# Edge path reworked to two-bank PSUM tensors, one semaphore step per unit, and later message and segment stages

A Trainium2 kernel in raw Bass, reviewed for correctness before it was run.

## The reference

~~~python
import numpy as np
import jax
import jax.numpy as jnp
def _softmax(x, axis=-1):
    return jax.nn.softmax(x, axis=axis)
def _gelu(x):
    return jax.nn.gelu(x, approximate=True)
def _silu(x):
    return jax.nn.silu(x)
def _sigmoid(x):
    return jax.nn.sigmoid(x)
def _layernorm(x, axis=-1, eps=1e-05):
    m = jnp.mean(x, axis=axis, keepdims=True)
    v = jnp.var(x, axis=axis, keepdims=True)
    return (x - m) / jnp.sqrt(v + eps)
def _scatter_add(tgt, idx, src, axis=0):
    return tgt.at[idx].add(src)
def _segment_sum(src, seg, n):
    return jax.ops.segment_sum(src, seg, n)
kernel_name = 'mk_gnn_preln_d1_gnn_r8_3109e3'
def setup_inputs(seed: int=0):
    np.random.seed(seed)
    _w = jnp.asarray
    def _rec_inputs():
        import jax
        import jax.numpy as jnp
        _gk = jax.random.key(seed)
        x = -0.0003713 + 1 * jax.random.normal(jax.random.fold_in(_gk, 1), (6250, 256), jnp.float32)
        _s = jax.random.randint(jax.random.fold_in(_gk, 2), (100000,), 0, 6250, jnp.int32)
        _d = jax.random.randint(jax.random.fold_in(_gk, 3), (100000,), 0, 6250, jnp.int32)
        _loop = jnp.arange(6250, dtype=jnp.int32)
        src = jnp.concatenate([_s, _d, _loop])
        dst = jnp.concatenate([_d, _s, _loop])
        _o = jnp.argsort(dst, stable=True)
        src = src[_o]
        dst = dst[_o]
        edge_attr_65 = 0.000166551 + 1.00014 * jax.random.normal(jax.random.fold_in(_gk, 11), (206250, 65), jnp.float32)
        return (x, src, dst, edge_attr_65)
    x, src, dst, edge_attr_65 = _rec_inputs()
    def _L0_gnn_setup():
        import jax, jax.numpy as jnp
        import numpy as np
        N_NODES = 6250
        N_EDGES = 100000
        D = 256
        F_EDGE = 64
        LN_EPS = 1e-05
        key = jax.random.key(seed)
        ks = jax.random.split(key, 12)
        s = 0.05
        return {'x': jax.random.normal(ks[0], (N_NODES, D), jnp.float32), 'edge_index': jax.random.randint(ks[1], (2, N_EDGES), 0, N_NODES, jnp.int64), 'edge_attr': jax.random.normal(ks[2], (N_EDGES, F_EDGE + 1), jnp.float32), 'W_e1': jax.random.normal(ks[3], (D, F_EDGE), jnp.float32) * s, 'b_e1': jnp.zeros((D,), jnp.float32), 'W_e2': jax.random.normal(ks[4], (D, D), jnp.float32) * s, 'b_e2': jnp.zeros((D,), jnp.float32), 'W_le': jax.random.normal(ks[5], (D, D), jnp.float32) * s, 'b_le': jnp.zeros((D,), jnp.float32), 'W_g1': jax.random.normal(ks[6], (D, D), jnp.float32) * s, 'b_g1': jnp.zeros((D,), jnp.float32), 'ln_g': jnp.ones((D,), jnp.float32), 'ln_b': jnp.zeros((D,), jnp.float32), 'W_g2': jax.random.normal(ks[7], (D, D), jnp.float32) * s, 'b_g2': jnp.zeros((D,), jnp.float32)}
    _L0_gnn_all = _L0_gnn_setup()
    _L0_gnn_in = {k: v for k, v in _L0_gnn_all.items() if k in ('W_e1', 'b_e1', 'W_e2', 'b_e2', 'W_le', 'b_le', 'W_g1', 'b_g1', 'ln_g', 'ln_b', 'W_g2', 'b_g2')}
    del _L0_gnn_all
    return {'x': x, 'src': src, 'dst': dst, 'edge_attr_65': edge_attr_65, 'L0_gnn_W_e1': _L0_gnn_in['W_e1'], 'L0_gnn_b_e1': _L0_gnn_in['b_e1'], 'L0_gnn_W_e2': _L0_gnn_in['W_e2'], 'L0_gnn_b_e2': _L0_gnn_in['b_e2'], 'L0_gnn_W_le': _L0_gnn_in['W_le'], 'L0_gnn_b_le': _L0_gnn_in['b_le'], 'L0_gnn_W_g1': _L0_gnn_in['W_g1'], 'L0_gnn_b_g1': _L0_gnn_in['b_g1'], 'L0_gnn_ln_g': _L0_gnn_in['ln_g'], 'L0_gnn_ln_b': _L0_gnn_in['ln_b'], 'L0_gnn_W_g2': _L0_gnn_in['W_g2'], 'L0_gnn_b_g2': _L0_gnn_in['b_g2']}
def reference(x, src, dst, edge_attr_65, L0_gnn_W_e1, L0_gnn_b_e1, L0_gnn_W_e2, L0_gnn_b_e2, L0_gnn_W_le, L0_gnn_b_le, L0_gnn_W_g1, L0_gnn_b_g1, L0_gnn_ln_g, L0_gnn_ln_b, L0_gnn_W_g2, L0_gnn_b_g2):
    import jax
    import jax.numpy as jnp
    def _L0_gnn_ref(x, edge_index, edge_attr, W_e1, b_e1, W_e2, b_e2, W_le, b_le, W_g1, b_g1, ln_g, ln_b, W_g2, b_g2):
        import jax, jax.numpy as jnp
        import numpy as np
        N_NODES = 6250
        N_EDGES = 100000
        D = 256
        F_EDGE = 64
        LN_EPS = 1e-05
        polarity = jnp.clip(edge_attr[:, 0:1], 0.0, 1.0)
        raw = edge_attr[:, 1:]
        e = jax.nn.relu(raw @ W_e1.T + b_e1) @ W_e2.T + b_e2
        gated = e * (polarity + 0.01)
        edge_emb = gated @ W_le.T + b_le
        src, dst = (edge_index[0], edge_index[1])
        msg = jax.nn.relu(x[src] + edge_emb)
        aggr = jax.ops.segment_sum(msg, dst, num_segments=x.shape[0])
        h = (x + aggr) @ W_g1.T + b_g1
        mu = jnp.mean(h, axis=-1, keepdims=True)
        var = jnp.mean(jnp.square(h - mu), axis=-1, keepdims=True)
        hn = (h - mu) * jax.lax.rsqrt(var + LN_EPS) * ln_g + ln_b
        return jax.nn.relu(hn) @ W_g2.T + b_g2
    edge_index = jnp.stack([src, dst])
    h = jnp.maximum(_layernorm(x, axis=-1), 0.0)
    x = x + _L0_gnn_ref(h, edge_index, edge_attr_65, L0_gnn_W_e1, L0_gnn_b_e1, L0_gnn_W_e2, L0_gnn_b_e2, L0_gnn_W_le, L0_gnn_b_le, L0_gnn_W_g1, L0_gnn_b_g1, L0_gnn_ln_g, L0_gnn_ln_b, L0_gnn_W_g2, L0_gnn_b_g2)
    return x
_drawn_inputs = setup_inputs
def setup_inputs(seed=0):
    import zlib
    import numpy as np
    out = dict(_drawn_inputs(seed))
    spreads = {'L0_gnn_b_e1': (0.0, 2.0),
     'L0_gnn_b_e2': (0.0, 0.445),
     'L0_gnn_b_le': (0.0, 0.1),
     'L0_gnn_b_g1': (0.0, 2.0),
     'L0_gnn_ln_g': (1.0, 0.2),
     'L0_gnn_ln_b': (0.0, 0.1),
     'L0_gnn_b_g2': (0.0, 0.1)}
    factors = {'edge_attr_65': 4.079, 'L0_gnn_W_e1': 4.893}
    for name, (base, spread) in spreads.items():
        noise = np.random.default_rng([zlib.crc32(name.encode()), seed]).standard_normal(out[name].shape)
        drawn = base * np.exp(spread * noise) if base else spread * noise
        out[name] = jnp.asarray(drawn.astype(out[name].dtype))
    for name, factor in factors.items():
        out[name] = (out[name] * factor).astype(out[name].dtype)
    return out
~~~

## The kernel before

This version passed the check below.

Parts that the change does not touch are left out, as marked.

~~~python
import concourse.bass as bass
from concourse import mybir
from contextlib import ExitStack
F32 = mybir.dt.float32
F32R = mybir.dt.float32r
I32 = mybir.dt.int32
ALU = mybir.AluOpType
ACT = mybir.ActivationFunctionType
AX = mybir.AxisListType
N = 6250
E = 206250
D = 256
F = 64
EPS = 1e-05
P = 128
NT = 49
NP = NT * P
LAST = N - (NT - 1) * P
ST = 125
NS = E // ST
TILES = (E + P - 1) // P
FULL = E // P
TAIL = E - FULL * P
UNITS = TILES // 4
GU = 7
GROUPS = (UNITS + GU - 1) // GU
GE = GU * 4 * P
TOP = NP - P
NR = 3
NX = 4
NM = 4
AHEAD = 5
FUSE = 8
SPLIT = 9
GATES = (4, 5, 7, 9)
OWN = 5
NODE_GROUPS = [(4 * g, min(4, NT - 4 * g)) for g in range((NT + 3) // 4)]
def gnn(nc, x, src, dst, src_m, dst_m, pol_m, pol, first, attrT, W_e1T, b_e1, b_e1r, W_e2, b_e2, W_leT, b_le,
        W_g1T, b_g1, ln_g, ln_b, W_g2T, b_g2, out):
    ctx = ExitStack()
    with ctx:
        tables = nc.dram_tensor("gather_table", [NP, D], F32, kind="Internal").ap()
        aggd = nc.dram_tensor("aggregate_table", [NP + P, D], F32, kind="Internal").ap()
        def sb(name, shape, dt=F32, c=ctx):
            return c.enter_context(nc.sbuf_tensor(name, shape, dt))
        def sem(name, c=ctx):
            return c.enter_context(nc.semaphore(name))
        bank = [ctx.enter_context(nc.psum_tensor(f"bank{i}", [P, 512], F32)) for i in range(8)]
        ident = sb("ident", [P, P])
        ones = sb("ones", [P, P])
        iota = sb("iota", [P, P])
        aggT = sb("aggT", [P, 2, NP])
        w1 = sb("w1", [P, D])
        w1r = sb("w1r", [P, 2, D], F32R)
        wcr = sb("wcr", [P, 2, 2, D], F32R)
        c2r = sb("c2r", [P, D], F32R)
        g1r = sb("g1r", [P, D], F32R)
        onr = sb("onr", [P, P], F32R)
        sidx = sb("sidx", [P, TILES], I32)
        slot = sb("slot", [P, TILES])
        gt = sb("gt", [P, TILES])
        base = sb("base", [P, GROUPS])
        base_i = sb("base_i", [1, GROUPS], I32)
        flag_i = sb("flag_i", [1, 1], I32)
        b1 = sb("b1", [P, 2])
# ... lines 66 to 71 left out
        wgr = sb("wgr", [P, 4, 2, D], F32R)
        st = sb("st", [P, NT, 6])
        mv = sb("mv", [P, NT, 2])
        rs = sb("rs", [P, NT])
        def setup(c):
            we2 = sb("we2", [P, 2, D], F32, c)
# ... lines 78 to 85 left out
            dst_i = sb("dst_i", [P, TILES], I32, c)
            first_i = sb("first_i", [P, GROUPS], I32, c)
            low2 = sb("low2", [P, 4], F32, c)
            bad = sb("bad", [P, 1], F32, c)
# ... lines 90 to 99 left out
            loads = [
                (w1[0:F, :], W_e1T), (w1[F:P, :], W_e1T),
                (btmp[64:65, :], b_e1r[None, :]), (btmp[96:97, :], b_e1r[None, :]),
                (b1[:, :], b_e1),
                (we2[:, :, :], W_e2.rearrange("(k p) n -> p k n", p=P)),
                (be2[:, :], b_e2),
                (wle[:, :, :], W_leT.rearrange("(k p) n -> p k n", p=P)),
                (wg1[:, :, :], W_g1T.rearrange("(k p) n -> p k n", p=P)),
                (bg1[:, :], b_g1[None, :]),
                (lng[:, :], ln_g),
                (lnb[:, :], ln_b),
# ... lines 111 to 126 left out
            def gpsimd(eng):
                eng.memset(dst_i[:, FULL:TILES], 0).then_inc(s_z, 1)
                eng.memset(sidx[:, FULL:TILES], 0).then_inc(s_z, 1)
                eng.memset(gt[:, FULL:TILES], 0.0).then_inc(s_z, 1)
                eng.memset(ones[:, :], 1.0).then_inc(s_m, 1)
                eng.memset(onr[:, :].bitcast(F32), 1.0).then_inc(s_m, 1)
                eng.memset(c2r[:, :].bitcast(F32), 0.0).then_inc(s_m, 1)
                eng.memset(g1r[:, :].bitcast(F32), 0.0).then_inc(s_m, 1)
                eng.memset(w1r[:, 1, :].bitcast(F32), 0.0).then_inc(s_m, 1)
                eng.iota(iota_i[:, :], pattern=[[1, P]], base=0, channel_multiplier=0).then_inc(s_io, 1)
                eng.wait_ge(s_z, 3)
                eng.wait_ge(s_m, 5)
                eng.wait_ge(s_io, 1)
                eng.memset(m2[64:P, :, :].bitcast(F32), 0.0).then_inc(r_m2, 1)
                eng.wait_ge(r_m2, 1)
                eng.memset(m2[64:65, :, :].bitcast(F32), 1.0).then_inc(r_m2, 1)
                eng.wait_ge(r_m2, 2)
                eng.memset(m2[96:97, :, :].bitcast(F32), 1.0).then_inc(r_m2, 1)
                eng.wait_ge(r_m2, 3)
            def gates(eng):
                eng.wait_ge(s_i, 16 * len(edges))
                for i, (c0, c1) in enumerate([(0, TILES // 2), (TILES // 2, TILES)]):
                    eng.tensor_scalar(gt[:, c0:c1], gt[:, c0:c1], 0.0, 1.0, ALU.max, ALU.min).then_inc(s_g, 1)
                    yield
                    eng.wait_ge(s_g, i + 1)
# ... lines 152 to 163 left out
            def count_bad(eng):
                eng.wait_ge(s_bad, 1)
                eng.wait_ge(s_m, 5)
                eng.matmul(bank[2][0:1, 0:1], bad[:, 0:1], ones[:, 0:1], start=True, stop=True).then_inc(s_f, 1)
            def vector(eng):
                n = [0]
# ... lines 170 to 198 left out
                link(eng.tensor_scalar(low2[:, 1:4:2], low2[:, 1:4:2], float(1 - P), None, ALU.is_lt))
                eng.tensor_reduce(bad[:, 0:1], low2[:, :], axis=AX.X, op=ALU.max).then_inc(s_bad, 1)
                yield
                eng.wait_ge(s_w, 16 * len(loads))
# ... lines 203 to 233 left out
        def nodes(c, tag, s_o):
# ... lines 235 to 237 left out
            G = len(NODE_GROUPS)
# ... lines 239 to 251 left out
            s_id = sem(f"s_id{tag}", c)
            def loads(eng, between=None):
                for g, (t, n) in enumerate(NODE_GROUPS[:-1]):
                    eng.dma_start(x_sb[:, t:t + n, :],
                                  x[t * P:(t + n) * P, :].rearrange("(t p) d -> p t d", p=P)).then_inc(s_x[g], 16)
                    if g == 0:
                        eng.dma_start(ble[:, :], b_le[None, :].broadcast_to([P, D])).then_inc(s_bl, 16)
                    if g == AHEAD and between is not None:
                        between(eng)
                eng.wait_ge(s_z, 1)
                eng.dma_start(x_sb[0:LAST, NT - 1, :], x[(NT - 1) * P:N, :]).then_inc(s_x[-1], 16)
            def stores(eng):
                for g, (t, n) in enumerate(NODE_GROUPS):
# ... lines 265 to 268 left out
            def vector(eng):
                eng.memset(x_sb[96:P, NT - 1, :], 0.0).then_inc(s_z, 1)
                for s in range(G + 1):
                    if s < G:
# ... lines 273 to 281 left out
                        eng.wait_ge(s_ag, s + 1)
                        eng.tensor_scalar(rs[:, t:t + n], mv[:, t:t + n, 1], EPS, None, ALU.add).then_inc(s_ep, 1)
                    if s >= 1:
                        t, n = NODE_GROUPS[s - 1]
# ... lines 286 to 288 left out
                        eng.scalar_tensor_tensor(out=nb[:, t:t + n], in0=mv[:, t:t + n, 0], scalar=-1.0,
                                                 in1=rs[:, t:t + n], op0=ALU.mult, op1=ALU.mult).then_inc(s_n, 1)
                    yield s
            def scalar(eng):
# ... lines 293 to 303 left out
                for g, (t, n) in enumerate(NODE_GROUPS):
# ... lines 305 to 310 left out
                    for j in range(n):
                        last = eng.activation(h[:, g % 2, j, :], x_sb[:, t + j, :], ACT.Relu,
                                              bias=nb[:, t + j:t + j + 1], scale=rs[:, t + j:t + j + 1])
                    last.then_inc(s_h, 1)
                    if g >= 1:
# ... lines 316 to 318 left out
            def gpsimd(eng):
# ... lines 320 to 324 left out
                for g, (t, n) in enumerate(NODE_GROUPS):
                    eng.wait_ge(s_h, g + 1)
                    eng.tensor_tensor(x_sb[:, t:t + n, :], h[:, g % 2, 0:n, :],
                                      ble[:, :].rearrange("p (a d) -> p a d", a=1).broadcast_to([P, n, D]),
                                      ALU.add).then_inc(s_hb, 1)
                    yield g
            def tensor(eng):
                eng.wait_ge(s_id, 2)
                for g, (t, n) in enumerate(NODE_GROUPS):
# ... lines 334 to 336 left out
                    for j in range(n):
                        for k in range(2):
                            last = eng.transpose(bank[4 + 2 * (g % 2) + k][:, j * P:j * P + P],
                                                 h[:, g % 2, j, k * P:k * P + P], ident[:, :])
                    last.then_inc(s_t, 1)
                    yield g
            return {"loads": loads, "stores": stores, "vector": vector, "scalar": scalar, "gpsimd": gpsimd,
                    "tensor": tensor}
        s_oa = sem("s_oa")
# ... lines 346 to 348 left out
        r_rl = sem("r_rl")
        r_cp = [sem(f"r_cp{i}") for i in range(NM)]
        r_l1 = sem("r_l1")
        early = ExitStack()
        raw = sb("raw", [F, NR, 1024], F32, early)
        m1 = sb("m1", [P, NM, 512], F32R, early)
        m2 = sb("m2", [P, NM, 512], F32R, early)
        def part(u):
            return raw[:, (u // 2) % NR, 512 * (u % 2):512 * (u % 2) + 512]
        def loaded(eng, u):
            eng.wait_ge(r_load[(u // 2) % NR], 16 * ((u // 2) // NR + 1))
        def load_raw(eng, n):
            w = min(1024, E - 1024 * n)
            eng.dma_start(raw[:, n % NR, 0:w], attrT[1:1 + F, 1024 * n:1024 * n + w]).then_inc(r_load[n % NR], 16)
        def raw_high(eng, u):
            loaded(eng, u)
            if u >= NM:
                eng.wait_ge(r_l1, 2 * (u - NM) + 2)
            eng.copy(m1[0:F, u % NM, :], part(u)).then_inc(r_rh, 1)
        def raw_low(eng, u):
            loaded(eng, u)
            eng.wait_ge(r_rh, u + 1)
            eng.tensor_tensor(m1[F:P, u % NM, :], part(u), m1[0:F, u % NM, :].bitcast(F32),
                              ALU.subtract).then_inc(r_rl, 1)
        def second(eng, u):
            eng.wait_ge(r_rh, u + 1)
            eng.dma_start(m2[0:F, u % NM, :].bitcast(F32), m1[0:F, u % NM, :].bitcast(F32)).then_inc(r_cp[u % NM], 16)
        def prepare():
            with ExitStack() as c:
                b = nodes(c, "a", s_oa)
                a = setup(c)
                block = c.enter_context(nc.Block())
                @block.sync
                def _(eng):
# ... lines 383 to 397 left out
                def _(eng):
                    a["gpsimd"](eng)
                    gates = a["gates"](eng)
                    for g in b["gpsimd"](eng):
                        if g in GATES:
                            next(gates, None)
                    for _ in gates:
                        pass
# ... lines 406 to 412 left out
                def _(eng):
                    own = a["vector"](eng)
                    for step in b["vector"](eng):
                        if step >= OWN:
                            next(own, None)
                    for _ in own:
                        pass
                    for u in range(3):
                        raw_low(eng, u)
        def nodes_again():
            with ExitStack() as c:
                s_ob = sem("s_ob", c)
                b = nodes(c, "b", s_ob)
                block = c.enter_context(nc.Block())
                @block.sync
                def _(eng):
# ... lines 429 to 439 left out
                        pass
                @block.tensor
                def _(eng):
                    for _ in b["tensor"](eng):
                        pass
                @block.vector
                def _(eng):
                    for _ in b["vector"](eng):
                        pass
        def edge_path():
            with ExitStack() as c:
                hx = sb("hx", [P, NX, 4, D], F32, c)
                mhl = sb("mhl", [P, 2, 4, 2, D], F32R, c)
                mh = mhl[:, :, :, 0, :]
                ml = mhl[:, :, :, 1, :]
                agw = sb("agw", [P, 2, D], F32, c)
                sb("still_stored", [P, NT * D - (NX * 4 + 2 * 4 + 2 * 4 + 2) * D], F32, c)
                hh = sb("hh", [P, 2, 2, 512], F32R, c)
                hl = sb("hl", [P, 2, 2, 512], F32R, c)
                oh = sb("oh", [P, 3, 4, P], F32R, c)
                away = sb("away", [P, 2, 4, P], F32, c)
                r_hx = [sem(f"r_hx{i}", c) for i in range(NX)]
                r_hh = sem("r_hh", c)
                r_hl = sem("r_hl", c)
                r_l2 = sem("r_l2", c)
                r_t = sem("r_t", c)
                r_mh = sem("r_mh", c)
                r_ml = sem("r_ml", c)
                r_oh = sem("r_oh", c)
                r_aw = sem("r_aw", c)
                r_sg = sem("r_sg", c)
                r_ev = sem("r_ev", c)
                r_su = sem("r_su", c)
                r_tr = sem("r_tr", c)
                r_ad = sem("r_ad", c)
                LA = [bank[0], bank[1]]
                LB = [bank[2], bank[3], bank[4], bank[5]]
                SG = [bank[6], bank[7]]
                block = c.enter_context(nc.Block())
                @block.sync
                def _(eng):
                    for n in range(NR, (UNITS + 1) // 2):
                        for u in range(max(3, 2 * (n - NR)), 2 * (n - NR) + 2):
                            second(eng, u)
                        eng.wait_ge(r_rl, 2 * (n - NR) + 2)
                        load_raw(eng, n)
                    for u in range(2 * ((UNITS + 1) // 2 - NR), UNITS):
                        second(eng, u)
                @block.gpsimd
                def _(eng):
                    eng.wait_ge(s_oa, 16 * len(NODE_GROUPS))
                    for u in range(UNITS):
                        if u >= NX:
                            eng.wait_ge(r_t, 2 * (u - NX) + 2)
                        for j in range(4):
                            t = 4 * u + j
                            eng.indirect_dma_start(out=hx[:, u % NX, j, :], out_offset=None, in_=tables,
                                                   in_offset=bass.IndirectOffsetOnAxis(ap=sidx[:, t:t + 1], axis=0)
                                                   ).then_inc(r_hx[u % NX], 16)
                @block.scalar
                def _(eng):
                    def hidden_high(u):
                        if u >= 2:
                            eng.wait_ge(r_l2, 2 * (u - 2) + 2)
                        for k in range(2):
                            eng.wait_ge(r_l1, 2 * u + k + 1)
                            eng.activation(hh[:, u % 2, k, :], LA[k][:, :], ACT.Relu).then_inc(r_hh, 1)
                    def message_high(u, q):
                        if u >= 2:
                            eng.wait_ge(r_sg, u - 1)
                        eng.wait_ge(r_t, 2 * u + q + 1)
                        eng.activation(mh[:, u % 2, 2 * q:2 * q + 2, :],
                                       LB[(2 * u + q) % 4][:, :].rearrange("p (j n) -> p j n", j=2),
                                       ACT.Relu).then_inc(r_mh, 1)
                    def onehot(u):
                        if u >= 2:
                            eng.wait_ge(r_oh, u - 1)
                        for j in range(4):
                            t = 4 * u + j
                            last = eng.activation(away[:, u % 2, j, :], iota[:, :], ACT.Abs, bias=slot[:, t:t + 1])
                        last.then_inc(r_aw, 1)
                    def onehot_end(u):
                        eng.wait_ge(r_aw, u + 1)
                        if u >= 3:
                            eng.wait_ge(r_sg, u - 2)
                        eng.activation(oh[:, u % 3, :, :], away[:, u % 2, :, :], ACT.Relu, bias=1.0,
                                       scale=-1.0).then_inc(r_oh, 1)
                    def window_out(g):
                        eng.wait_ge(r_sg, min(GU * g + GU, UNITS))
                        if g >= 2:
                            eng.wait_ge(r_tr, g - 1)
                        eng.copy(agw[:, g % 2, :], SG[g % 2][:, 0:D]).then_inc(r_ev, 1)
                    hidden_high(0)
                    onehot(0)
                    onehot_end(0)
                    for u in range(UNITS):
                        if u + 1 < UNITS:
                            hidden_high(u + 1)
                        if u >= 1:
                            onehot_end(u)
                        if u + 3 < UNITS:
                            raw_high(eng, u + 3)
                        if u + 1 < UNITS:
                            onehot(u + 1)
                        message_high(u, 0)
                        message_high(u, 1)
                        if u % GU == 0 and u >= GU:
                            window_out(u // GU - 1)
                    window_out(GROUPS - 1)
                @block.vector
                def _(eng):
                    def hidden_low(u):
                        if u >= 2:
                            eng.wait_ge(r_l2, 2 * (u - 2) + 2)
                        for k in range(2):
                            eng.wait_ge(r_hh, 2 * u + k + 1)
                            eng.scalar_tensor_tensor(out=hl[:, u % 2, k, :], in0=LA[k][:, :], scalar=0.0,
                                                     in1=hh[:, u % 2, k, :].bitcast(F32),
                                                     op0=ALU.max, op1=ALU.subtract).then_inc(r_hl, 1)
                    def total(u):
                        eng.wait_ge(r_hx[u % NX], 64 * (u // NX + 1))
                        for q in range(2):
                            eng.wait_ge(r_l2, 2 * u + q + 1)
                            for j in range(2):
                                t = 4 * u + 2 * q + j
                                b = LB[(2 * u + q) % 4][:, D * j:D * j + D]
                                last = eng.scalar_tensor_tensor(out=b, in0=b, scalar=gt[:, t:t + 1],
                                                                in1=hx[:, u % NX, 2 * q + j, :],
                                                                op0=ALU.mult, op1=ALU.add)
                            last.then_inc(r_t, 1)
                    def message_low(u):
                        if u >= 2:
                            eng.wait_ge(r_sg, u - 1)
                        for q in range(2):
                            eng.wait_ge(r_mh, 2 * u + q + 1)
                            eng.scalar_tensor_tensor(out=ml[:, u % 2, 2 * q:2 * q + 2, :],
                                                     in0=LB[(2 * u + q) % 4][:, :].rearrange("p (j n) -> p j n", j=2),
                                                     scalar=0.0,
                                                     in1=mh[:, u % 2, 2 * q:2 * q + 2, :].bitcast(F32),
                                                     op0=ALU.max, op1=ALU.subtract).then_inc(r_ml, 1)
                    def window_sum(g):
                        eng.wait_ge(r_ev, g + 1)
                        eng.tensor_tensor(agw[:, g % 2, :], agw[:, g % 2, :], SG[g % 2][:, D:2 * D],
                                          ALU.add).then_inc(r_su, 1)
                    def window_add(g):
                        b0 = eng.value_load(base_i[0:1, g:g + 1], min_val=0, max_val=TOP)
                        eng.wait_ge(r_tr, g + 1)
                        if g >= 1:
                            eng.wait_ge(r_ad, g)
                        to = aggT[:, :, bass.ds(b0, P)]
                        eng.tensor_tensor(to, to, SG[g % 2][:, 0:2 * P].rearrange("p (k n) -> p k n", k=2),
                                          ALU.add).then_inc(r_ad, 1)
                    hidden_low(0)
                    for u in range(UNITS):
                        if u + 1 < UNITS:
                            hidden_low(u + 1)
                        if u % GU == 1 and u >= GU:
                            window_sum(u // GU - 1)
                        total(u)
                        if u + 3 < UNITS:
                            raw_low(eng, u + 3)
                        message_low(u)
                        if u % GU == 2 and u >= GU:
                            window_add(u // GU - 1)
                    if (UNITS - 1) % GU < 1:
                        window_sum(GROUPS - 2)
                    if (UNITS - 1) % GU < 2:
                        window_add(GROUPS - 2)
                    window_sum(GROUPS - 1)
                    window_add(GROUPS - 1)
                @block.tensor
                def _(eng):
                    c2w = c2r[:, :].rearrange("p (a n) -> p a n", a=1).broadcast_to([P, 2, D])
                    def first_layer(u):
                        eng.wait_ge(r_rl, u + 1)
                        eng.wait_ge(r_cp[u % NM], 16 * (u // NM + 1))
                        if u == 0:
                            eng.wait_ge(r_m2, 3)
                        for k in range(2):
                            if u >= 1:
                                eng.wait_ge(r_hl, 2 * (u - 1) + k + 1)
                            eng.matmul(LA[k][:, :], w1r[:, 0, k * P:k * P + P], m1[:, u % NM, :], start=True, stop=False)
                            eng.matmul(LA[k][:, :], w1r[:, 1, k * P:k * P + P], m2[:, u % NM, :],
                                       start=False, stop=True).then_inc(r_l1, 1)
                    def second_layer(u):
                        eng.wait_ge(r_hh, 2 * u + 2)
                        eng.wait_ge(r_hl, 2 * u + 2)
                        for q in range(2):
                            if u >= 2:
                                eng.wait_ge(r_ml, 2 * (u - 2) + q + 1)
                            eng.matmul(LB[(2 * u + q) % 4][:, :], onr[:, :], c2w, start=True, stop=False)
                            for j in range(2):
                                o = LB[(2 * u + q) % 4][:, D * j:D * j + D]
                                e0 = (2 * q + j) * P
                                for k in range(2):
                                    eng.matmul(o, hh[:, u % 2, k, e0:e0 + P], wcr[:, 0, k, :], start=False, stop=False)
                                    eng.matmul(o, hh[:, u % 2, k, e0:e0 + P], wcr[:, 1, k, :], start=False, stop=False)
                                    last = eng.matmul(o, hl[:, u % 2, k, e0:e0 + P], wcr[:, 0, k, :],
                                                      start=False, stop=(j == 1 and k == 1))
                            last.then_inc(r_l2, 1)
                    def segment(u):
                        g = u // GU
                        eng.wait_ge(r_ml, 2 * u + 2)
                        eng.wait_ge(r_oh, u + 1)
                        if u % GU == 0 and g >= 2:
                            eng.wait_ge(r_ad, g - 1)
                        ends = u % GU == GU - 1 or u == UNITS - 1
                        for j in range(4):
                            last = eng.matmul(SG[g % 2][:, :], oh[:, u % 3, j, :], mhl[:, u % 2, j, :, :],
                                              start=(u % GU == 0 and j == 0), stop=(ends and j == 3))
                        last.then_inc(r_sg, 1)
                    def window_turn(g):
                        eng.wait_ge(r_su, g + 1)
                        for k in range(2):
                            last = eng.transpose(SG[g % 2][:, k * P:k * P + P], agw[:, g % 2, k * P:k * P + P], ident[:, :])
                        last.then_inc(r_tr, 1)
                    first_layer(0)
                    for u in range(UNITS):
                        if u + 1 < UNITS:
                            first_layer(u + 1)
                        second_layer(u)
                        if u >= 1:
                            segment(u - 1)
                        if u % GU == 1 and u >= GU:
                            window_turn(u // GU - 1)
                    if (UNITS - 1) % GU < 1:
                        window_turn(GROUPS - 2)
                    segment(UNITS - 1)
                    window_turn(GROUPS - 1)
        def general_path(tag):
            with ExitStack() as c:
                zz = sb(f"zz{tag}", [P, 2, D], F32, c)
                raw = sb(f"raw{tag}", [F, ST], F32, c)
                pl = sb(f"pol{tag}", [ST, 1], F32, c)
                gate = sb(f"gate{tag}", [ST, 1], F32, c)
                si = sb(f"si{tag}", [ST, 1], I32, c)
                di = sb(f"di{tag}", [ST, 1], I32, c)
                dbi = sb(f"dbi{tag}", [ST, ST], I32, c)
                df = sb(f"df{tag}", [ST, 1], F32, c)
                dbf = sb(f"dbf{tag}", [ST, ST], F32, c)
# ... lines 680 to 688 left out
                ti = sb(f"ti{tag}", [ST, 1], I32, c)
                hx = sb(f"hx{tag}", [ST, D], F32, c)
                hid = sb(f"hid{tag}", [P, 2, ST], F32, c)
                msg = sb(f"msg{tag}", [ST, D], F32, c)
# ... lines 693 to 698 left out
                with nc.Block() as block:
# ... lines 700 to 712 left out
                    def _(eng):
                        eng.wait_ge(s0, 1)
                        for t in range(0, NT + 1, 2):
                            eng.dma_start(aggd[t * P:(t + 2) * P, :].rearrange("(t p) d -> p t d", p=P),
                                          zz[:, :, :]).then_inc(s3, 16)
                        eng.wait_ge(s3, 16 * len(range(0, NT + 1, 2)))
                sl = sem(f"s_l{tag}", c)
                sg = sem(f"s_ga{tag}", c)
# ... lines 721 to 729 left out
                with nc.Fori(0, NS) as i:
# ... lines 731 to 741 left out
                    with nc.Block() as block:
                        @block.sync
                        def _(eng):
                            e0 = i * ST
                            eng.dma_start(raw[:, :], attrT[1:1 + F, bass.ds(e0, ST)]).then_inc(sl, 16)
                            eng.dma_start(pl[:, :], pol[bass.ds(e0, ST)][:, None]).then_inc(sl, 16)
                            eng.dma_start(si[:, :], src[bass.ds(e0, ST)][:, None]).then_inc(sl, 16)
                            eng.dma_start(di[:, :], dst[bass.ds(e0, ST)][:, None]).then_inc(sl, 16)
                            eng.dma_start(dbi[:, :], dst[bass.ds(e0, ST)][None, :].broadcast_to([ST, ST])).then_inc(sl, 16)
                        @block.gpsimd
                        def _(eng):
# ... lines 753 to 756 left out
                            eng.indirect_dma_start(out=aggd,
                                                   out_offset=bass.IndirectOffsetOnAxis(ap=ti[:, 0:1], axis=0),
                                                   in_=ssum[:, :], in_offset=None, compute_op=ALU.add).then_inc(s_sc, 16)
                            eng.wait_ge(s_sc, 16)
                        @block.tensor
                        def _(eng):
# ... lines 763 to 767 left out
                            for k in range(2):
                                eng.matmul(bank[2][0:ST, 0:D], hid[:, k, :], wc[:, k, :], start=(k == 0), stop=False)
                            eng.matmul(bank[2][0:ST, 0:D], ones[0:1, 0:ST], c2[:, :], start=False, stop=True).then_inc(s_l2, 1)
                            eng.wait_ge(s_ms, 1)
                            eng.matmul(bank[3][0:ST, 0:D], eq[:, :], msr[:, :], start=True, stop=True).then_inc(s_sum, 1)
                        @block.scalar
                        def _(eng):
# ... lines 775 to 779 left out
                        def _(eng):
# ... lines 781 to 799 left out
                            link(eng.scalar_tensor_tensor(out=msg[:, :], in0=bank[2][0:ST, 0:D], scalar=gate[:, 0:1],
                                                          in1=hx[:, :], op0=ALU.mult, op1=ALU.add))
                            eng.tensor_scalar(msr[:, :], msg[:, :], 0.0, None, ALU.max).then_inc(s_ms, 1)
                            eng.wait_ge(s_sum, 1)
                            eng.tensor_copy(ssum[:, :], bank[3][0:ST, 0:D]).then_inc(s_ss, 1)
                ag = sb(f"ag{tag}", [P, 2, D], F32, c)
                s_al = [sem(f"s_al{tag}{i}", c) for i in range(2)]
                s_at = sem(f"s_at{tag}", c)
                s_ad = sem(f"s_ad{tag}", c)
                with nc.Block() as block:
# ... lines 810 to 825 left out
                    def _(eng):
                        for t in range(NT):
                            eng.wait_ge(s_at, t + 1)
                            to = aggT[:, :, t * P:(t + 1) * P]
                            eng.tensor_tensor(to, bank[t % 2][:, 0:2 * P].rearrange("p (k n) -> p k n", k=2), to,
                                              ALU.add).then_inc(s_ad, 1)
        def node_update():
            with ExitStack() as c:
                G = len(NODE_GROUPS)
# ... lines 835 to 868 left out
                def _(eng):
# ... lines 870 to 872 left out
                    eng.wait_ge(u_z, 1)
                    eng.dma_start(x_sb[0:LAST, NT - 1, :], x[(NT - 1) * P:N, :]).then_inc(u_x[-1], 16)
                    for g, (t, n) in enumerate(NODE_GROUPS):
                        eng.wait_ge(u_y, npairs(g + 1))
# ... lines 877 to 883 left out
                def _(eng):
                    for g, (t, n) in enumerate(NODE_GROUPS):
                        if g >= 2:
# ... lines 887 to 889 left out
                            eng.tensor_tensor(al[:, g % 2, :, 0:n * P], aggT[:, :, t * P:(t + n) * P],
                                              ah[:, g % 2, :, 0:n * P].bitcast(F32), ALU.subtract).then_inc(u_al, 1)
                        eng.wait_ge(u_x[g], 16)
                        eng.tensor_tensor(x_sb[:, t:t + n, :], x_sb[:, t:t + n, :],
                                          bg2[:, :].rearrange("p (a d) -> p a d", a=1).broadcast_to([P, n, D]),
                                          ALU.add).then_inc(u_xb, 1)
                @block.scalar
                def _(eng):
# ... lines 898 to 902 left out
                    def stash(g):
                        if g >= 4:
                            eng.wait_ge(u_t, g - 3)
                        for i, (p, j, m) in enumerate(pairs(g)):
                            eng.wait_ge(u_g1, npairs(g) + i + 1)
                            eng.copy(g1[:, g % 4, j:j + m, :],
                                     bank[p % 4][:, 0:m * D].rearrange("p (j d) -> p j d", j=m)).then_inc(u_cp, 1)
                    def root(g):
                        t, n = NODE_GROUPS[g]
# ... lines 912 to 938 left out
                def _(eng):
                    eng.memset(x_sb[96:P, NT - 1, :], 0.0).then_inc(u_z, 1)
                    for g, (t, n) in enumerate(NODE_GROUPS[:2]):
                        eng.wait_ge(u_ah, g + 1)
                        eng.tensor_tensor(al[:, g, :, :], aggT[:, :, t * P:(t + n) * P],
                                          ah[:, g, :, :].bitcast(F32), ALU.subtract).then_inc(u_al, 1)
                    def stats(g):
                        t, n = NODE_GROUPS[g]
# ... lines 947 to 951 left out
                    def moments(g):
# ... lines 953 to 957 left out
                        eng.wait_ge(u_ag, g + 1)
                        eng.tensor_scalar(rs[:, t:t + n], mv[:, t:t + n, 1], EPS, None, ALU.add).then_inc(u_ep, 1)
                    def norm(g):
                        t, n = NODE_GROUPS[g]
# ... lines 962 to 968 left out
                    def low(g):
                        n = NODE_GROUPS[g][1]
                        eng.wait_ge(u_rh, g + 1)
                        eng.tensor_tensor(rl[:, g % 3, :, 0:n * P], rt[:, g % 2, :, 0:n * P],
                                          rh[:, g % 3, :, 0:n * P].bitcast(F32), ALU.subtract).then_inc(u_rl, 1)
                    def finish(g):
                        t, n = NODE_GROUPS[g]
                        eng.wait_ge(u_xb, g + 1)
                        for i, (p, j, m) in enumerate(pairs(g)):
                            eng.wait_ge(u_g2, npairs(g) + i + 1)
                            eng.tensor_tensor(x_sb[:, t + j:t + j + m, :],
                                              bank[6 + p % 2][:, 0:m * D].rearrange("p (j d) -> p j d", j=m),
                                              x_sb[:, t + j:t + j + m, :], ALU.add).then_inc(u_y, 1)
                    for s in range(G + 6):
                        if 0 <= s - 6 < G:
# ... lines 984 to 1043 left out
def kernel(**inputs):
# ... lines 1045 to 1065 left out
    for name, a in data:
        a = _np.ascontiguousarray(a)
        arrays[f"in_{name}"] = a
        args.append(nc.dram_tensor(f"in_{name}", a.shape, _mybir.dt.from_np(a.dtype), kind="ExternalInput").ap())
    o = nc.dram_tensor("out_0", (N, D), _mybir.dt.float32, kind="ExternalOutput").ap()
# ... lines 1071 to 1074 left out
~~~

## The change

The change cuts instruction and semaphore overhead in the edge path. PSUM is allocated as four two-bank tensors, so one ScalarE or VectorE instruction covers a whole 512-edge unit where two were needed, and each stage signals once per unit. The message split moves one trip after the aggregation input is formed and the segment matmul two trips after the second layer, so engines wait less on each other. Message buffers grow to three slots and one-hot buffers to four, and window closing moves later to match.

~~~diff
--- before.py
+++ after.py
@@ -28,8 +28,10 @@
 TOP = NP - P
 NR = 3
 NX = 4
 NM = 4
+NS3 = 3
+NO = 4
 AHEAD = 5
 FUSE = 8
 SPLIT = 9
 GATES = (4, 5, 7, 9)
@@ -44,9 +46,10 @@
         def sb(name, shape, dt=F32, c=ctx):
             return c.enter_context(nc.sbuf_tensor(name, shape, dt))
         def sem(name, c=ctx):
             return c.enter_context(nc.semaphore(name))
-        bank = [ctx.enter_context(nc.psum_tensor(f"bank{i}", [P, 512], F32)) for i in range(8)]
+        pair = [ctx.enter_context(nc.psum_tensor(f"pair{i}", [P, 2, 512], F32)) for i in range(4)]
+        bank = [pair[i // 2][:, i % 2, :] for i in range(8)]
         ident = sb("ident", [P, P])
         ones = sb("ones", [P, P])
         iota = sb("iota", [P, P])
         aggT = sb("aggT", [P, 2, NP])
@@ -362,9 +365,9 @@
             eng.dma_start(raw[:, n % NR, 0:w], attrT[1:1 + F, 1024 * n:1024 * n + w]).then_inc(r_load[n % NR], 16)
         def raw_high(eng, u):
             loaded(eng, u)
             if u >= NM:
-                eng.wait_ge(r_l1, 2 * (u - NM) + 2)
+                eng.wait_ge(r_l1, u - NM + 1)
             eng.copy(m1[0:F, u % NM, :], part(u)).then_inc(r_rh, 1)
         def raw_low(eng, u):
             loaded(eng, u)
             eng.wait_ge(r_rh, u + 1)
@@ -448,16 +451,16 @@
                         pass
         def edge_path():
             with ExitStack() as c:
                 hx = sb("hx", [P, NX, 4, D], F32, c)
-                mhl = sb("mhl", [P, 2, 4, 2, D], F32R, c)
+                mhl = sb("mhl", [P, NS3, 4, 2, D], F32R, c)
                 mh = mhl[:, :, :, 0, :]
                 ml = mhl[:, :, :, 1, :]
                 agw = sb("agw", [P, 2, D], F32, c)
-                sb("still_stored", [P, NT * D - (NX * 4 + 2 * 4 + 2 * 4 + 2) * D], F32, c)
+                sb("still_stored", [P, NT * D - (NX * 4 + NS3 * 8 + 2) * D], F32, c)
                 hh = sb("hh", [P, 2, 2, 512], F32R, c)
                 hl = sb("hl", [P, 2, 2, 512], F32R, c)
-                oh = sb("oh", [P, 3, 4, P], F32R, c)
+                oh = sb("oh", [P, NO, 4, P], F32R, c)
                 away = sb("away", [P, 2, 4, P], F32, c)
                 r_hx = [sem(f"r_hx{i}", c) for i in range(NX)]
                 r_hh = sem("r_hh", c)
                 r_hl = sem("r_hl", c)
@@ -471,12 +474,15 @@
                 r_ev = sem("r_ev", c)
                 r_su = sem("r_su", c)
                 r_tr = sem("r_tr", c)
                 r_ad = sem("r_ad", c)
-                LA = [bank[0], bank[1]]
-                LB = [bank[2], bank[3], bank[4], bank[5]]
+                LA = pair[0]
+                LB = [pair[1], pair[2]]
                 SG = [bank[6], bank[7]]
                 block = c.enter_context(nc.Block())
+                def closes(u, late):
+                    g = u // GU - 1
+                    return g if g >= 0 and u % GU == late and g < GROUPS - 2 else None
                 @block.sync
                 def _(eng):
                     for n in range(NR, (UNITS + 1) // 2):
                         for u in range(max(3, 2 * (n - NR)), 2 * (n - NR) + 2):
@@ -489,9 +495,9 @@
                 def _(eng):
                     eng.wait_ge(s_oa, 16 * len(NODE_GROUPS))
                     for u in range(UNITS):
                         if u >= NX:
-                            eng.wait_ge(r_t, 2 * (u - NX) + 2)
+                            eng.wait_ge(r_t, u - NX + 1)
                         for j in range(4):
                             t = 4 * u + j
                             eng.indirect_dma_start(out=hx[:, u % NX, j, :], out_offset=None, in_=tables,
                                                    in_offset=bass.IndirectOffsetOnAxis(ap=sidx[:, t:t + 1], axis=0)
@@ -499,18 +505,16 @@
                 @block.scalar
                 def _(eng):
                     def hidden_high(u):
                         if u >= 2:
-                            eng.wait_ge(r_l2, 2 * (u - 2) + 2)
-                        for k in range(2):
-                            eng.wait_ge(r_l1, 2 * u + k + 1)
-                            eng.activation(hh[:, u % 2, k, :], LA[k][:, :], ACT.Relu).then_inc(r_hh, 1)
-                    def message_high(u, q):
-                        if u >= 2:
-                            eng.wait_ge(r_sg, u - 1)
-                        eng.wait_ge(r_t, 2 * u + q + 1)
-                        eng.activation(mh[:, u % 2, 2 * q:2 * q + 2, :],
-                                       LB[(2 * u + q) % 4][:, :].rearrange("p (j n) -> p j n", j=2),
+                            eng.wait_ge(r_l2, u - 1)
+                        eng.wait_ge(r_l1, u + 1)
+                        eng.activation(hh[:, u % 2, :, :], LA[:, :, :], ACT.Relu).then_inc(r_hh, 1)
+                    def message_high(u):
+                        if u >= NS3:
+                            eng.wait_ge(r_sg, u - NS3 + 1)
+                        eng.wait_ge(r_t, u + 1)
+                        eng.activation(mh[:, u % NS3, :, :], LB[u % 2][:, :, :].rearrange("p a (j n) -> p (a j) n", j=2),
                                        ACT.Relu).then_inc(r_mh, 1)
                     def onehot(u):
                         if u >= 2:
                             eng.wait_ge(r_oh, u - 1)
@@ -519,65 +523,60 @@
                             last = eng.activation(away[:, u % 2, j, :], iota[:, :], ACT.Abs, bias=slot[:, t:t + 1])
                         last.then_inc(r_aw, 1)
                     def onehot_end(u):
                         eng.wait_ge(r_aw, u + 1)
-                        if u >= 3:
-                            eng.wait_ge(r_sg, u - 2)
-                        eng.activation(oh[:, u % 3, :, :], away[:, u % 2, :, :], ACT.Relu, bias=1.0,
+                        if u >= NO:
+                            eng.wait_ge(r_sg, u - NO + 1)
+                        eng.activation(oh[:, u % NO, :, :], away[:, u % 2, :, :], ACT.Relu, bias=1.0,
                                        scale=-1.0).then_inc(r_oh, 1)
                     def window_out(g):
                         eng.wait_ge(r_sg, min(GU * g + GU, UNITS))
                         if g >= 2:
                             eng.wait_ge(r_tr, g - 1)
                         eng.copy(agw[:, g % 2, :], SG[g % 2][:, 0:D]).then_inc(r_ev, 1)
                     hidden_high(0)
-                    onehot(0)
-                    onehot_end(0)
-                    for u in range(UNITS):
+                    for u in range(UNITS + 1):
                         if u + 1 < UNITS:
                             hidden_high(u + 1)
-                        if u >= 1:
-                            onehot_end(u)
+                        if 1 <= u:
+                            message_high(u - 1)
+                            onehot_end(u - 1)
                         if u + 3 < UNITS:
                             raw_high(eng, u + 3)
-                        if u + 1 < UNITS:
-                            onehot(u + 1)
-                        message_high(u, 0)
-                        message_high(u, 1)
-                        if u % GU == 0 and u >= GU:
-                            window_out(u // GU - 1)
+                        if u < UNITS:
+                            onehot(u)
+                        g = closes(u, 2)
+                        if g is not None:
+                            window_out(g)
+                    window_out(GROUPS - 2)
                     window_out(GROUPS - 1)
                 @block.vector
                 def _(eng):
                     def hidden_low(u):
                         if u >= 2:
-                            eng.wait_ge(r_l2, 2 * (u - 2) + 2)
-                        for k in range(2):
-                            eng.wait_ge(r_hh, 2 * u + k + 1)
-                            eng.scalar_tensor_tensor(out=hl[:, u % 2, k, :], in0=LA[k][:, :], scalar=0.0,
-                                                     in1=hh[:, u % 2, k, :].bitcast(F32),
-                                                     op0=ALU.max, op1=ALU.subtract).then_inc(r_hl, 1)
+                            eng.wait_ge(r_l2, u - 1)
+                        eng.wait_ge(r_hh, u + 1)
+                        eng.scalar_tensor_tensor(out=hl[:, u % 2, :, :], in0=LA[:, :, :], scalar=0.0,
+                                                 in1=hh[:, u % 2, :, :].bitcast(F32),
+                                                 op0=ALU.max, op1=ALU.subtract).then_inc(r_hl, 1)
                     def total(u):
                         eng.wait_ge(r_hx[u % NX], 64 * (u // NX + 1))
-                        for q in range(2):
-                            eng.wait_ge(r_l2, 2 * u + q + 1)
-                            for j in range(2):
-                                t = 4 * u + 2 * q + j
-                                b = LB[(2 * u + q) % 4][:, D * j:D * j + D]
-                                last = eng.scalar_tensor_tensor(out=b, in0=b, scalar=gt[:, t:t + 1],
-                                                                in1=hx[:, u % NX, 2 * q + j, :],
-                                                                op0=ALU.mult, op1=ALU.add)
-                            last.then_inc(r_t, 1)
+                        eng.wait_ge(r_l2, u + 1)
+                        for j in range(4):
+                            t = 4 * u + j
+                            b = LB[u % 2][:, j // 2, D * (j % 2):D * (j % 2) + D]
+                            last = eng.scalar_tensor_tensor(out=b, in0=b, scalar=gt[:, t:t + 1],
+                                                            in1=hx[:, u % NX, j, :],
+                                                            op0=ALU.mult, op1=ALU.add)
+                        last.then_inc(r_t, 1)
                     def message_low(u):
-                        if u >= 2:
-                            eng.wait_ge(r_sg, u - 1)
-                        for q in range(2):
-                            eng.wait_ge(r_mh, 2 * u + q + 1)
-                            eng.scalar_tensor_tensor(out=ml[:, u % 2, 2 * q:2 * q + 2, :],
-                                                     in0=LB[(2 * u + q) % 4][:, :].rearrange("p (j n) -> p j n", j=2),
-                                                     scalar=0.0,
-                                                     in1=mh[:, u % 2, 2 * q:2 * q + 2, :].bitcast(F32),
-                                                     op0=ALU.max, op1=ALU.subtract).then_inc(r_ml, 1)
+                        if u >= NS3:
+                            eng.wait_ge(r_sg, u - NS3 + 1)
+                        eng.wait_ge(r_mh, u + 1)
+                        eng.scalar_tensor_tensor(out=ml[:, u % NS3, :, :],
+                                                 in0=LB[u % 2][:, :, :].rearrange("p a (j n) -> p (a j) n", j=2),
+                                                 scalar=0.0, in1=mh[:, u % NS3, :, :].bitcast(F32),
+                                                 op0=ALU.max, op1=ALU.subtract).then_inc(r_ml, 1)
                     def window_sum(g):
                         eng.wait_ge(r_ev, g + 1)
                         eng.tensor_tensor(agw[:, g % 2, :], agw[:, g % 2, :], SG[g % 2][:, D:2 * D],
                                           ALU.add).then_inc(r_su, 1)
@@ -589,23 +588,25 @@
                         to = aggT[:, :, bass.ds(b0, P)]
                         eng.tensor_tensor(to, to, SG[g % 2][:, 0:2 * P].rearrange("p (k n) -> p k n", k=2),
                                           ALU.add).then_inc(r_ad, 1)
                     hidden_low(0)
-                    for u in range(UNITS):
+                    for u in range(UNITS + 1):
                         if u + 1 < UNITS:
                             hidden_low(u + 1)
-                        if u % GU == 1 and u >= GU:
-                            window_sum(u // GU - 1)
-                        total(u)
+                        if u >= 1:
+                            message_low(u - 1)
+                        g = closes(u, 3)
+                        if g is not None:
+                            window_sum(g)
+                        g = closes(u, 4)
+                        if g is not None:
+                            window_add(g)
+                        if u < UNITS:
+                            total(u)
                         if u + 3 < UNITS:
                             raw_low(eng, u + 3)
-                        message_low(u)
-                        if u % GU == 2 and u >= GU:
-                            window_add(u // GU - 1)
-                    if (UNITS - 1) % GU < 1:
-                        window_sum(GROUPS - 2)
-                    if (UNITS - 1) % GU < 2:
-                        window_add(GROUPS - 2)
+                    window_sum(GROUPS - 2)
+                    window_add(GROUPS - 2)
                     window_sum(GROUPS - 1)
                     window_add(GROUPS - 1)
                 @block.tensor
                 def _(eng):
@@ -614,58 +615,58 @@
                         eng.wait_ge(r_rl, u + 1)
                         eng.wait_ge(r_cp[u % NM], 16 * (u // NM + 1))
                         if u == 0:
                             eng.wait_ge(r_m2, 3)
+                        if u >= 1:
+                            eng.wait_ge(r_hl, u)
                         for k in range(2):
-                            if u >= 1:
-                                eng.wait_ge(r_hl, 2 * (u - 1) + k + 1)
-                            eng.matmul(LA[k][:, :], w1r[:, 0, k * P:k * P + P], m1[:, u % NM, :], start=True, stop=False)
-                            eng.matmul(LA[k][:, :], w1r[:, 1, k * P:k * P + P], m2[:, u % NM, :],
-                                       start=False, stop=True).then_inc(r_l1, 1)
+                            eng.matmul(LA[:, k, :], w1r[:, 0, k * P:k * P + P], m1[:, u % NM, :], start=True, stop=False)
+                            last = eng.matmul(LA[:, k, :], w1r[:, 1, k * P:k * P + P], m2[:, u % NM, :],
+                                              start=False, stop=True)
+                        last.then_inc(r_l1, 1)
                     def second_layer(u):
-                        eng.wait_ge(r_hh, 2 * u + 2)
-                        eng.wait_ge(r_hl, 2 * u + 2)
+                        eng.wait_ge(r_hl, u + 1)
+                        if u >= 2:
+                            eng.wait_ge(r_ml, u - 1)
                         for q in range(2):
-                            if u >= 2:
-                                eng.wait_ge(r_ml, 2 * (u - 2) + q + 1)
-                            eng.matmul(LB[(2 * u + q) % 4][:, :], onr[:, :], c2w, start=True, stop=False)
+                            eng.matmul(LB[u % 2][:, q, :], onr[:, :], c2w, start=True, stop=False)
                             for j in range(2):
-                                o = LB[(2 * u + q) % 4][:, D * j:D * j + D]
+                                o = LB[u % 2][:, q, D * j:D * j + D]
                                 e0 = (2 * q + j) * P
                                 for k in range(2):
                                     eng.matmul(o, hh[:, u % 2, k, e0:e0 + P], wcr[:, 0, k, :], start=False, stop=False)
                                     eng.matmul(o, hh[:, u % 2, k, e0:e0 + P], wcr[:, 1, k, :], start=False, stop=False)
                                     last = eng.matmul(o, hl[:, u % 2, k, e0:e0 + P], wcr[:, 0, k, :],
                                                       start=False, stop=(j == 1 and k == 1))
-                            last.then_inc(r_l2, 1)
+                        last.then_inc(r_l2, 1)
                     def segment(u):
                         g = u // GU
-                        eng.wait_ge(r_ml, 2 * u + 2)
+                        eng.wait_ge(r_ml, u + 1)
                         eng.wait_ge(r_oh, u + 1)
                         if u % GU == 0 and g >= 2:
                             eng.wait_ge(r_ad, g - 1)
                         ends = u % GU == GU - 1 or u == UNITS - 1
                         for j in range(4):
-                            last = eng.matmul(SG[g % 2][:, :], oh[:, u % 3, j, :], mhl[:, u % 2, j, :, :],
+                            last = eng.matmul(SG[g % 2][:, :], oh[:, u % NO, j, :], mhl[:, u % NS3, j, :, :],
                                               start=(u % GU == 0 and j == 0), stop=(ends and j == 3))
                         last.then_inc(r_sg, 1)
                     def window_turn(g):
                         eng.wait_ge(r_su, g + 1)
                         for k in range(2):
                             last = eng.transpose(SG[g % 2][:, k * P:k * P + P], agw[:, g % 2, k * P:k * P + P], ident[:, :])
                         last.then_inc(r_tr, 1)
                     first_layer(0)
-                    for u in range(UNITS):
+                    for u in range(UNITS + 2):
                         if u + 1 < UNITS:
                             first_layer(u + 1)
-                        second_layer(u)
-                        if u >= 1:
-                            segment(u - 1)
-                        if u % GU == 1 and u >= GU:
-                            window_turn(u // GU - 1)
-                    if (UNITS - 1) % GU < 1:
-                        window_turn(GROUPS - 2)
-                    segment(UNITS - 1)
+                        if u < UNITS:
+                            second_layer(u)
+                        if u >= 2:
+                            segment(u - 2)
+                        g = closes(u, 3)
+                        if g is not None:
+                            window_turn(g)
+                    window_turn(GROUPS - 2)
                     window_turn(GROUPS - 1)
         def general_path(tag):
             with ExitStack() as c:
                 zz = sb(f"zz{tag}", [P, 2, D], F32, c)
~~~

## The check

The check is the build for the chip, then a run in the instruction-level simulator with its race detector on. The run must end, and the outputs must be finite and agree with the reference within bounds. The ways it can end:

A. it passes
B. a data race: two accesses to the same memory (SBUF, PSUM or DRAM) that nothing orders, a PSUM bank conflict among them
C. a semaphore race: a wait that different increments can meet, or an increment or clear that is not ordered with a wait and can change what the wait sees
D. deadlock or hang: instructions wait on each other for ever, whether the build finds the cycle, the simulator stops, or the run times out
E. NaN or inf turns up in an output or on the way
F. wrong values: finite, but they differ from the reference by more than the check allows
G. a read of memory that was never written or still holds another tile's data, or an access out of bounds
H. the build refuses the kernel: no space, an operand or instruction that the hardware rules do not allow, or a check of the builder such as low-precision accumulation
I. the chip stops the program with an error

## The review, before the run

Sizes: `TILES` = 1612, `UNITS` = 403, `GROUPS` = 58. The last group holds units 399 to 402.

**Semaphore counts.** `r_l1`, `r_hh`, `r_hl`, `r_l2`, `r_t`, `r_mh` and `r_ml` now rise once per unit, and every wait follows.
- `raw_high` waits `r_l1` at `u - NM + 1`, so `first_layer(u-4)` is done.
- The gather waits `r_t` at `u - NX + 1`, so `total(u-4)` has released the `hx` slot.
- `hidden_high` and `hidden_low` wait `r_l2` at `u - 1`, so `second_layer(u-2)` has released `hh` and `hl`.
- No wait keeps the old `2 * u` form. Each of these counters is raised by one engine only.

**PSUM.**
- `LA`: `first_layer(u)` waits `r_hl, u`. `hidden_low(u-1)` itself followed `r_hh`, so both readers are finished before PE writes.
- `LB[u % 2]`: the chain is `r_l2`, `r_t`, `r_mh`, `r_ml`, and `second_layer(u)` waits `r_ml, u - 1`, which is `message_low(u-2)`. Only one engine is in a pair at a time.
- Dropping the `r_hh` wait in `second_layer` is safe, since `r_hl` implies it.
- `SG`: the chain is `r_sg`, `r_ev`, `r_su`, `r_tr`, `r_ad`, and the first segment of group g waits `r_ad, g - 1`. Adjacent groups use banks 6 and 7 of one tensor, but these are separate physical banks. Per the Trainium skill's PSUM page, a start flag clears only its own 2 KiB bank, so transposes in one bank leave the other's accumulation alone.

**SBUF slots.**
- `mhl` has three slots. Both message writers wait `r_sg` at `u - 2`, so `segment(u-3)` is done.
- `oh` has four slots, and `onehot_end(u)` waits `r_sg` at `u - 3`.
- `away` keeps two slots with `r_oh, u - 1`.
- `agw` is rewritten after `r_tr, g - 1`, which is `window_turn(g-2)`.

**Overlay on the earlier store.** `hx`, `mhl` and `agw` take 16D + 24D + 2D = 42D. `still_stored` becomes 7D, so `hh` still starts at 49D, past the node tile whose store may be in flight. `mhl` is first written after `r_t`, which follows the gathers issued after `s_oa`.

**Space.** `oh` grows by 2 KiB per partition. The edge path proper needs about 77 KiB, and `raw`, `m1` and `m2` add 28 KiB. The node update's buffers, as their indexing suggests, need about 113 KiB without those early buffers, so this is not the peak.

**Deadlock.** In trip u, PE needs `hidden_low(u)` and `message_low(u-2)`, both from vector trip u-1. Scalar needs `first_layer(u+1)` from PE trip u and `total(u-1)` from vector trip u-1. Vector needs `hidden_high(u+1)` and `message_high(u-1)` from scalar trip u, and `second_layer(u)` from PE trip u. Nothing points forward.
- Window g: its last segment, 7g+6, runs in PE trip 7g+8 and `window_out` in scalar trip 7g+9.
- `window_sum` runs in vector trip 7g+10 and `window_turn` late in PE trip 7g+10.
- `window_add` runs in vector trip 7g+11. Group g+2 starts in PE trip 7g+16.

**Tail.** `closes` returns only groups 0 to 55, the last at trips 394 to 396. Groups 56 and 57 are closed after the loops on every engine, in matching order. `segment(399)` needs `r_ad` at 56, met by `window_add(55)`. PE's two extra trips run segments 401 and 402. The extra scalar and vector trip handles message 402, and `onehot_end(402)` runs there too. No group is closed twice or skipped.

**Layout and numerics.** `second_layer` puts tile 2q+j at bank q, column D·j. `total` reads `j // 2` and `D * (j % 2)`, which is the same place. The `"p a (j n) -> p (a j) n"` merge is legal because strides 512 and 256×2 agree. Each matmul output stays within one bank. The arithmetic is unchanged. The last unit's unloaded columns still hold old finite data.

**Least trusted.** The two-bank reads in `hidden_high`, `hidden_low` and the message stages, and `bank` entries becoming access patterns in unseen lines. The Trainium skill's errata page says trn2 can read several PSUM banks in one instruction, and `mh` was already a sliced access pattern sliced again.

Chances: A 0.88, B 0.03, C 0.01, D 0.02, E 0.005, F 0.02, G 0.005, H 0.025, I 0.005.

Forecast: A

## The result

The version passed the check. It also gave the right result on a Trainium2 chip.

## Which parts matter

Each of these was run through the same check:

- the change without its part at lines 553 to 632 (from `eng.wait_ge(r_l2, 2 * (u - 2) + 2)`) of the kernel before: was refused by the build ("AssertionError: scalar_tensor_tensor partition size mismatch: AP[0] has 128 partitions, AP[1] has 2 partitions /   line 1041, in gnn: edge_path() /   line 552, in edge_path: @block.vector")

## Why

The partial run decides one point. With the vector body and the top of the matmul code left in the old form, the build refused it: "scalar_tensor_tensor partition size mismatch: AP[0] has 128 partitions, AP[1] has 2 partitions". `LA` had become `pair[0]`, of shape `[P, 2, 512]`. The old `LA[k][:, :]` then takes index k out of the partition dimension and leaves 2 × 512. The new `LA[:, :, :]` and `LA[:, k, :]` keep all 128 partitions. The shape of `LA` and every index into `LA` therefore had to change together.

The rest is reasoned from the code and agrees with the pass. None of the slips named below was run.

**Counts.** Seven counters now step once per unit, and every wait on them was rewritten or, for `r_hh` in `second_layer`, dropped. Suppose `raw_high` had kept `2 * (u - NM) + 2`. For unit 7 it would ask for 8. `first_layer(7)` needs `raw_low(7)`, which needs `raw_high(7)`, so `r_l1` could not pass 7 and the engines would stop.

**LA and LB.** `first_layer(u)` waits `r_hl, u`, and `hidden_low(u-1)` itself followed `r_hh`, so both readers of `LA` are finished. `second_layer` no longer waits on `r_hh`, because `eng.wait_ge(r_hl, u + 1)` implies it. `LB[u % 2]` passes through `r_l2`, `r_t`, `r_mh` and `r_ml`, and is written again after `r_ml, u - 1`, which is `message_low(u-2)`. Raising `r_l2` inside the q loop again would double the count, and `total` could start before its unit was finished.

**Slots.** `mhl[:, u % NS3]` is rewritten after `r_sg` reaches `u - NS3 + 1`, so `segment(u-3)` has read it. `oh` uses `NO` in the same way. One constant sets size, index and wait. Leaving the size and index at two with a wait built on three would let units 401 and 402 overwrite what `segment(399)` and `segment(400)` still read.

**Windows.** For the groups closed inside the loops, `segment(7g+6)` runs in tensor trip 7g+8, `window_out(g)` in scalar trip 7g+9, `window_sum` and `window_turn` in trip 7g+10, and `window_add` in vector trip 7g+11. Group g+2 starts in tensor trip 7g+16, behind `r_ad`.

**Tail.** There are 403 units and 58 groups. `range(UNITS + 2)` reaches trip 404, which runs `segment(402)`. With one trip fewer, `r_sg` would end at 402 while `window_out(57)` waits for `min(GU * g + GU, UNITS)` = 403, a hang. Without `g < GROUPS - 2`, scalar trip 401 would close group 56, and the call after the loop would close it again. `r_ev` would then run one ahead of the groups.

**Overlay.** `hx`, `mhl` and `agw` take 42D and the filler 7D, so `hh` still begins after 49D. `message_high(0)` waits on `r_t`, which follows gathers issued after `s_oa`.

**Not settled.** The partial run stopped at a shape check, so it says nothing about the waits or the slot counts. No run shows whether fewer slots with matching waits would also pass.

## On a chip

This version also gave the right result on a Trainium2 chip, so the simulator pass was borne out there for the inputs and timing of that run. The Trainium skill's PSUM page says that engines meeting in one bank and quadrant raise an error and that colliding reads mostly get wrong data; the waits on the `LA`, `LB` and `SG` banks are what rule this out, rather than any one run's timing.

## The review in hindsight

The forecast of A was right. The steps that decided it were the count of each once-per-unit semaphore against its waits, the trip numbers of a window from segment to add, and the tail: `closes` stopping at group 55, and the two extra tensor trips that run segments 401 and 402.

It named the two-bank reads, and `bank` entries becoming access patterns in unseen lines, as the place of least trust. The only partial run failed at an old-style index into the new pair, which is neither of these, so it confirms neither worry; the full version's pass shows that the build took both. The review also matched the layouts on both sides: `second_layer` writes tile 2q+j where `total` reads it through `j // 2` and `D * (j % 2)`.

The deadlock paragraph lists the needs of each trip without the `r_sg` waits for slot reuse. They point to earlier tensor trips, so the conclusion stands. The space estimate for the node update rested on indexing, as it said, and the build bore out that the kernel fits.

## What to carry to other kernels

When a buffer becomes one tensor with an extra dimension, revisit every index into it: an old `LA[k][:, :]` then picks a partition, and the build here refused it on the partition count. When a semaphore goes from several steps per unit to one, recompute each wait with a real unit number, and check that a dropped wait is implied by one that remains. When stages move later, count the last trips of every engine's loop and check that each group is closed exactly once.
